# A change to a kernel

A Trainium2 kernel in Tile for eight cores. Each change is traced through the code before it is run; then its result is given, and at the end why.

## The inputs

From the reference program:

~~~python
kernel_name = 'mk_macaron_d1_jaxref_r4_75b678'
_drawn_inputs = setup_float32
def setup_float32(seed: int=0):
    np.random.seed(seed)
    _w = jnp.asarray
    def _L0_attn_setup():
        import jax, jax.numpy as jnp
        import numpy as np
        D_MODEL = 256
        D_K = 256
        B = 4
        T = 512
        key = jax.random.key(0)
        k_x, k_q, k_k, k_v = jax.random.split(key, 4)
        s = 1.0 / np.sqrt(D_MODEL)
        return {'x': jax.random.normal(k_x, (B, T, D_MODEL), dtype=jnp.float32), 'Wq': jax.random.normal(k_q, (D_MODEL, D_K), dtype=jnp.float32) * s, 'Wk': jax.random.normal(k_k, (D_MODEL, D_K), dtype=jnp.float32) * s, 'Wv': jax.random.normal(k_v, (D_MODEL, D_K), dtype=jnp.float32) * s}
    _L0_attn_in = _L0_attn_setup()
    def _L0_ffn_setup():
        import jax, jax.numpy as jnp
        import numpy as np
        BLOCK = 16
        _GRID = jnp.array([0.0, 0.5, 1.0, 1.5, 2.0, 3.0, 4.0, 6.0], dtype=jnp.float32)
        _MID = jnp.array([0.25, 0.75, 1.25, 1.75, 2.5, 3.5, 5.0], dtype=jnp.float32)
        def fp4_quant_dequant(x):
            shape = x.shape
            xb = x.reshape(shape[:-1] + (shape[-1] // BLOCK, BLOCK))
            scale = jnp.max(jnp.abs(xb), axis=-1, keepdims=True) / 6.0
            scale = jnp.maximum(scale, jnp.float32(1e-12))
            xn = xb / scale
            idx = jnp.searchsorted(_MID, jnp.abs(xn))
            q = _GRID[idx] * jnp.sign(xn) * scale
            return q.reshape(shape)
        def fp4_linear(x, w):
            xq = fp4_quant_dequant(x)
            wq = fp4_quant_dequant(w)
            return jnp.einsum('bsk,nk->bsn', xq, wq)
        key = jax.random.key(0)
        k1, k2, k3, k4 = jax.random.split(key, 4)
        H, I = (256, 704)
        x = jax.random.normal(k1, (4, 1024, H), dtype=jnp.float32)
        w_gate = jax.random.normal(k2, (I, H), dtype=jnp.float32) * 0.02
        w_up = jax.random.normal(k3, (I, H), dtype=jnp.float32) * 0.02
        w_down = jax.random.normal(k4, (H, I), dtype=jnp.float32) * 0.02
        return {'x': x, 'w_gate': w_gate, 'w_up': w_up, 'w_down': w_down}
    _L0_ffn_in = _L0_ffn_setup()
    _d = {'L0_attn_x': _L0_attn_in['x'], 'L0_attn_Wq': _L0_attn_in['Wq'], 'L0_attn_Wk': _L0_attn_in['Wk'], 'L0_attn_Wv': _L0_attn_in['Wv'], 'L0_ffn_w_gate': _L0_ffn_in['w_gate'], 'L0_ffn_w_up': _L0_ffn_in['w_up'], 'L0_ffn_w_down': _L0_ffn_in['w_down']}
    _x0 = _d['L0_attn_x']
    _d['L0_attn_x'] = jax.random.normal(jax.random.fold_in(jax.random.key(0), 1), (4, 2048, 256), dtype=_x0.dtype)
    del _x0
    return _d
def setup_float32(seed=0):
    import zlib
    import numpy as np
    out = dict(_drawn_inputs(seed))
    spreads = {}
    factors = {}
    for name, (base, spread) in spreads.items():
        noise = np.random.default_rng([zlib.crc32(name.encode()), seed]).standard_normal(out[name].shape)
        drawn = base * np.exp(spread * noise) if base else spread * noise
        out[name] = jnp.asarray(drawn.astype(out[name].dtype))
    for name, factor in factors.items():
        out[name] = (out[name] * factor).astype(out[name].dtype)
    return out
def setup_inputs():
    return {k: jnp.asarray(v).astype(jnp.bfloat16) for k, v in setup_float32(0).items()}
~~~

## The kernel

This version passes the check below.

~~~python
import numpy as np
import concourse.bass as bass
from concourse import mybir
from concourse.masks import make_identity
F32 = mybir.dt.float32
BF = mybir.dt.bfloat16
F16 = mybir.dt.float16
I16 = mybir.dt.int16
ALU = mybir.AluOpType
ACTF = mybir.ActivationFunctionType
AX = mybir.AxisListType
NT = 8
NU = 4
D = 256
I = 704
NB_X = 16
NB_H = 44
SHIFT = 16384.0
C6 = SHIFT / 6.0
FLOOR = 1e-12 * SHIFT
EPS = 1e-5
GROUPS = [list(range(8))]
def input_shard_spec():
    return {
        "L0_attn_x": (("core_a", "core_b"), None, None),
        "L0_ffn_w_gate": (("core_a", "core_b", "hbm"), None),
        "L0_ffn_w_up": (("core_a", "core_b", "hbm"), None),
        "L0_ffn_w_down": (("core_a", "core_b", "hbm"), None),
    }
def kernel(tc, ins, outs):
    nc = tc.nc
    x = ins["L0_attn_x"]
    out = outs[0]
    with (
        tc.sbuf_pool(name="const", bufs=1) as cp,
        tc.sbuf_pool(name="keep", bufs=1) as kp,
        tc.sbuf_pool(name="work", bufs=3) as wp,
        tc.psum_pool(name="pg", bufs=2) as pg,
        tc.psum_pool(name="pu", bufs=2) as pu,
        tc.psum_pool(name="ptp", bufs=2) as ptp,
        tc.psum_pool(name="pacc", bufs=2) as pacc,
        nc.allow_low_precision(reason="bf16 operands"),
    ):
        pid = nc.partition_id()
        par = pid % 2
        pair = pid // 2
        xin = kp.tile([128, NT, D], BF, name="xin")
        wgu_my = cp.tile([128, 2, 2, 88], BF, name="wgu_my")
        wgu = cp.tile([128, 4, 8, 88], BF, name="wgu")
        wd_my = cp.tile([128, 6, 32], BF, name="wd_my")
        wd = cp.tile([128, 6, 8, 32], BF, name="wd")
        kall = [kp.tile([128, 8, 2, 2, 128], BF, name=f"kall{t}") for t in range(NU)]
        oall = [kp.tile([128, 8, D], BF, name=f"oall{t}") for t in range(NT)]
        kmine = [kp.tile([128, 2, 2, 128], BF, name=f"kmine{t}") for t in range(NU)]
        kpair = [kp.tile([128, 2, 2, 2, 128], BF, name=f"kpair{t}") for t in range(NU)]
        omine = [kp.tile([128, D], BF, name=f"omine{t}") for t in range(NT)]
        x1 = [kp.tile([128, D], F32, name=f"x1_{t}") for t in range(NT)]
        x2 = [kp.tile([128, D], F32, name=f"x2_{t}") for t in range(NT)]
        qT = [kp.tile([128, 2, 128], BF, name=f"qT{t}") for t in range(NT)]
        vv = [kp.tile([128, 2, D + 1], BF, name=f"vv{t}") for t in range(NT)]
        wgu_raw = cp.tile([88, 2, D], BF, name="wgu_raw")
        for g, nm in enumerate(("L0_ffn_w_gate", "L0_ffn_w_up")):
            (nc.scalar, nc.sync)[g].dma_start(out=wgu_raw[:, g, :], in_=ins[nm][:, :])
        xr = x[0, :, :].rearrange("(i h p) d -> h p i d", h=2, p=128)
        for c in range(2):
            nc.sync.dma_start(
                out=xin[:, 4 * c:4 * c + 4, :],
                in_=xr[bass.ds(par, 1), :, 4 * c:4 * c + 4, :].rearrange("o p i d -> (o p) i d"),
            )
        wd_raw = cp.tile([32, I], BF, name="wd_raw")
        nc.scalar.dma_start(out=wd_raw[:], in_=ins["L0_ffn_w_down"][:, :])
        wqkv = cp.tile([128, 3, 2, D], BF, name="wqkv")
        for w_, nm in enumerate(("L0_attn_Wq", "L0_attn_Wk", "L0_attn_Wv")):
            nc.sync.dma_start(out=wqkv[:, w_], in_=ins[nm][:, :].rearrange("(c p) k -> p c k", p=128))
        tri = np.triu(np.ones((128, 128), np.float32))
        m0 = np.concatenate([tri, np.zeros((128, 128), np.float32)], 1)
        m1 = np.concatenate([np.ones((128, 128), np.float32), tri], 1)
        mtab = nc.inline_tensor(np.stack([m0, m1]).astype(np.float32), name="masktab")
        mask = cp.tile([128, 2, 128], BF, name="mask")
        nc.gpsimd.dma_start(
            out=mask[:].rearrange("p a b -> p (a b)"),
            in_=mtab[bass.ds(par, 1), :, :].rearrange("o p f -> (o p) f"),
        )
        ident = cp.tile([128, 128], BF, name="ident")
        make_identity(nc, ident[:])
        pwe = cp.tile([128, 2], F32, name="pwe")
        nc.gpsimd.memset(pwe[:], -0.5)
        for t in range(NT):
            nc.gpsimd.memset(vv[t][:, :, D:D + 1], 1.0)
        nc.gpsimd.memset(wd_my[0:64, 5, :], 0.0)
        def rnd(v, n, eng_add):
            w = wp.tile(list(v.shape), F16, name=f"rnd_a{n}", bufs=1)
            q = wp.tile(list(v.shape), F16, name=f"rnd_q{n}", bufs=1)
            if eng_add is nc.gpsimd:
                nc.gpsimd.tensor_scalar(out=w[:].bitcast(I16), in0=v[:].bitcast(I16), scalar1=1.0,
                                        scalar2=255.0, op0=ALU.mult, op1=ALU.add)
            else:
                nc.vector.tensor_scalar(out=w[:].bitcast(I16), in0=v[:].bitcast(I16), scalar1=255.0,
                                        scalar2=None, op0=ALU.add)
            nc.vector.tensor_scalar(out=q[:].bitcast(I16), in0=w[:].bitcast(I16), scalar1=-512,
                                    scalar2=None, op0=ALU.bitwise_and)
            return q
        def quant_weight(raw, dq, np_, ng, nb, half):
            n = ng * nb
            am = wp.tile([np_, n], F32, name="w_am")
            s = wp.tile([np_, n], F32, name="w_s")
            r = wp.tile([np_, n], F32, name="w_r")
            v = wp.tile([np_, ng * nb * 16], F16, name=f"w_v{nb}", bufs=1)
            nc.vector.tensor_reduce(out=am[:], in_=raw.rearrange("p g (b j) -> p (g b) j", j=16),
                                    op=ALU.max, axis=AX.X, apply_absolute_value=True)
            nc.vector.tensor_scalar(out=s[:], in0=am[:], scalar1=C6, scalar2=FLOOR, op0=ALU.mult, op1=ALU.max)
            nc.vector.reciprocal(out=r[:], in_=s[:])
            for g in range(ng):
                sl = slice(g * nb, (g + 1) * nb)
                ev = slice(g * nb * 16, (g + 1) * nb * 16)
                nc.vector.tensor_tensor(
                    out=v[:, ev].rearrange("p (j b) -> p j b", j=16),
                    in0=raw[:, g, :].rearrange("p (b j) -> p j b", j=16),
                    in1=r[:, sl].unsqueeze(1).broadcast_to([np_, 16, nb]), op=ALU.mult)
            q = rnd(v, f"w{nb}", nc.vector)
            if half:
                nc.vector.tensor_scalar(out=s[:], in0=s[:], scalar1=0.5, scalar2=None, op0=ALU.mult)
            for g in range(ng):
                sl = slice(g * nb, (g + 1) * nb)
                ev = slice(g * nb * 16, (g + 1) * nb * 16)
                nc.vector.tensor_tensor(
                    out=dq[:, g, :].rearrange("p (j b) -> p j b", j=16),
                    in0=q[:, ev].rearrange("p (j b) -> p j b", j=16),
                    in1=s[:, sl].unsqueeze(1).broadcast_to([np_, 16, nb]), op=ALU.mult)
        with tc.collective(
            replica_groups=GROUPS,
            shared_outs=[wgu[:], wd[:], *[k[:] for k in kall], *[o[:] for o in oall]],
            sems=2 + NU + NT,
        ) as cc:
            sem = cc.sems
            wgu_dq = cp.tile([88, 2, D], BF, name="wgu_dq")
            quant_weight(wgu_raw[:], wgu_dq[:], 88, 2, NB_X, False)
            tp = ptp.tile([128, 4, 88], BF, name="tp")
            for g in range(2):
                for c in range(2):
                    nc.tensor.transpose(tp[:, 2 * g + c, :], wgu_dq[:, g, c * 128:(c + 1) * 128], ident[:88, :88])
            nc.scalar.copy(out=wgu_my[:].rearrange("p g c n -> p (g c) n"), in_=tp[:])
            inc = cc.remote_dma_broadcast_einops(
                wgu[:], wgu_my[:].rearrange("p g c n -> p (g c) n"), remote_sem=sem[0], repeat="R p k n -> S p k R n")
            cc.wait_inc(sem[0], inc, acquire=[wgu[:]])
            wd_dq = cp.tile([32, 1, I], BF, name="wd_dq")
            quant_weight(wd_raw[:].unsqueeze(1), wd_dq[:], 32, 1, NB_H, True)
            tp = ptp.tile([128, 6, 32], BF, name="tp")
            for c in range(6):
                lo = c * 128 if c < 5 else I - 128
                nc.tensor.transpose(tp[:, c, :], wd_dq[:, 0, lo:lo + 128], ident[:32, :32])
            nc.scalar.copy(out=wd_my[:, :5, :], in_=tp[:, :5, :])
            nc.scalar.copy(out=wd_my[64:128, 5, :], in_=tp[64:128, 5, :])
            inc = cc.remote_dma_broadcast_einops(
                wd[:], wd_my[:], remote_sem=sem[1], repeat="R p k n -> S p k R n")
            cc.wait_inc(sem[1], inc, acquire=[wd[:]])
            wT = cp.tile([128, 2, 2, D], BF, name="wT")
            for w_ in range(2):
                tp = ptp.tile([128, 2, D], BF, name="tp")
                for c in range(2):
                    for k in range(2):
                        nc.tensor.transpose(tp[:, k, c * 128:(c + 1) * 128],
                                            wqkv[:, w_, c, k * 128:(k + 1) * 128], ident[:])
                nc.scalar.copy(out=wT[:, w_], in_=tp[:])
            amat = cp.tile([128, 2, D], BF, name="amat")
            acc = pacc.tile([128, 2, D], F32, name="acc")
            for c in range(2):
                for k in range(2):
                    nc.tensor.matmul(acc[:, c, :], lhsT=wT[:, 0, k, c * 128:(c + 1) * 128], rhs=wT[:, 1, k, :],
                                     start=(k == 0), stop=(k == 1))
            nc.scalar.copy(out=amat[:], in_=acc[:])
            def stats(n, srcs, tag):
                st = wp.tile([128, n, 6], F32, name=f"st{tag}")
                mv = wp.tile([128, n, 2], F32, name=f"mv{tag}")
                ve = wp.tile([128, n], F32, name=f"ve{tag}")
                rs = wp.tile([128, n], F32, name=f"rs{tag}")
                nm = wp.tile([128, n], F32, name=f"nm{tag}")
                for i in range(n):
                    nc.vector.bn_stats(out=st[:, i, :], in_=srcs[i])
                for i in range(n):
                    nc.vector.bn_aggr(out=mv[:, i, :], in_=st[:, i, :])
                nc.gpsimd.tensor_scalar(out=ve[:], in0=mv[:, :, 1], scalar1=EPS, scalar2=None, op0=ALU.add)
                nc.gpsimd.tensor_tensor(out=rs[:], in0=ve[:], in1=pwe[:, :n], op=ALU.pow)
                nc.vector.scalar_tensor_tensor(out=nm[:], in0=mv[:, :, 0], scalar=-1.0, in1=rs[:],
                                               op0=ALU.mult, op1=ALU.mult)
                return rs, nm
            def fp4(src, n, nb, tag):
                w = nb * 16
                am = wp.tile([128, n, nb], F32, name=f"{tag}_am")
                s = wp.tile([128, n, nb], BF, name=f"{tag}_s")
                r = wp.tile([128, n, nb], BF, name=f"{tag}_r")
                v = wp.tile([128, n, w], F16, name=f"{tag}_v", bufs=2)
                a = wp.tile([128, n, w], F16, name=f"{tag}_a", bufs=2)
                q = wp.tile([128, n, w], F16, name=f"{tag}_q", bufs=2)
                dq = wp.tile([128, n, w], BF, name=f"{tag}_dq", bufs=2)
                v4 = lambda t: t[:].rearrange("p n (j b) -> p n j b", j=16)
                nc.vector.tensor_reduce(out=am[:], in_=src[:].rearrange("p n (j b) -> p n b j", j=16),
                                        op=ALU.max, axis=AX.X, apply_absolute_value=True)
                nc.vector.tensor_scalar(out=s[:], in0=am[:], scalar1=C6, scalar2=FLOOR, op0=ALU.mult, op1=ALU.max)
                nc.vector.reciprocal(out=r[:], in_=s[:])
                nc.vector.tensor_tensor(out=v4(v), in0=v4(src),
                                        in1=r[:].unsqueeze(2).broadcast_to([128, n, 16, nb]), op=ALU.mult)
                for i in range(n):
                    nc.gpsimd.tensor_scalar(out=a[:, i].bitcast(I16), in0=v[:, i].bitcast(I16), scalar1=1.0,
                                            scalar2=255.0, op0=ALU.mult, op1=ALU.add)
                    nc.vector.tensor_scalar(out=q[:, i].bitcast(I16), in0=a[:, i].bitcast(I16), scalar1=-512,
                                            scalar2=None, op0=ALU.bitwise_and)
                    nc.gpsimd.tensor_tensor(
                        out=dq[:, i].rearrange("p (j b) -> p j b", j=16),
                        in0=q[:, i].rearrange("p (j b) -> p j b", j=16),
                        in1=s[:, i].unsqueeze(1).broadcast_to([128, 16, nb]), op=ALU.mult)
                return dq
            class Unit:
                def __init__(self, first, ts):
                    self.first, self.ts, self.n = first, ts, len(ts)
                def src(self, i):
                    return xin[:, self.ts[i], :] if self.first else x2[self.ts[i]][:]
                def a(self):
                    n = self.n
                    rs, nm = stats(n, [self.src(i) for i in range(n)], "f")
                    xc = wp.tile([128, n, D], BF, name="xc")
                    for i in range(n):
                        nc.scalar.activation(xc[:, i].rearrange("p (j b) -> p b j", j=16),
                                             self.src(i).rearrange("p (b j) -> p b j", j=16), ACTF.Identity,
                                             bias=nm[:, i:i + 1], scale=rs[:, i:i + 1])
                    self.xq = fp4(xc, n, NB_X, "x")
                def b(self):
                    self.xT = []
                    for i in range(self.n):
                        tp = ptp.tile([128, 2, 128], BF, name="tp")
                        for c in range(2):
                            nc.tensor.transpose(tp[:, c, :], self.xq[:, i, c * 128:(c + 1) * 128], ident[:])
                        xT = wp.tile([128, 2, 128], BF, name="xT", bufs=6)
                        nc.scalar.copy(out=xT[:], in_=tp[:])
                        self.xT.append(xT)
                def c(self):
                    self.silus = []
                    self.hb = wp.tile([128, self.n, I], BF, name="hb", bufs=2)
                    for i in range(self.n):
                        for hf in range(2):
                            g = pg.tile([128, 512], F32, name="g")
                            u = pu.tile([128, 512], F32, name="u")
                            for w_, dst in ((0, g), (1, u)):
                                for c in range(2):
                                    nc.tensor.matmul(
                                        dst[:, :352], lhsT=self.xT[i][:, c, :],
                                        rhs=wgu[:, 2 * w_ + c].rearrange("p r n -> p (r n)")
                                        .rearrange("p (b j) -> p j b", j=16)[:, 8 * hf:8 * hf + 8, :],
                                        start=(c == 0), stop=(c == 1))
                            sg = wp.tile([128, 352], BF, name="sg")
                            self.silus.append(nc.scalar.activation(sg[:], g[:, :352], ACTF.Silu))
                            nc.vector.tensor_tensor(out=self.hb[:, i, 352 * hf:352 * hf + 352], in0=u[:, :352],
                                                    in1=sg[:], op=ALU.mult)
                def d(self):
                    self.hq = fp4(self.hb, self.n, NB_H, "h")
                def e(self):
                    for i, t in enumerate(self.ts):
                        tp = ptp.tile([128, 6, 128], BF, name="tp")
                        for c in range(6):
                            lo = c * 128 if c < 5 else I - 128
                            nc.tensor.transpose(tp[:, c, :], self.hq[:, i, lo:lo + 128], ident[:])
                        hT = wp.tile([128, 6, 128], BF, name="hT")
                        nc.scalar.copy(out=hT[:], in_=tp[:])
                        acc = pacc.tile([128, 2 * D], F32, name="acc")
                        for c in range(6):
                            nc.tensor.matmul(acc[:, :D], lhsT=hT[:, c, :], rhs=wd[:, c, :, :],
                                             start=(c == 0), stop=(c == 5 and not self.first))
                        if self.first:
                            nc.tensor.matmul(acc[:, :D], lhsT=ident[:], rhs=xin[:, t, :], start=False, stop=True)
                            nc.scalar.copy(out=x1[t][:], in_=acc[:, :D])
                        else:
                            nc.vector.tensor_tensor(out=omine[t][:], in0=acc[:, :D], in1=x2[t][:], op=ALU.add)
                            store(t)
            def prep_attn(u):
                ts = (2 * u, 2 * u + 1)
                rs, nm = stats(2, [x1[t][:] for t in ts], "p")
                xn = wp.tile([128, 2, D], BF, name="xn")
                for i, t in enumerate(ts):
                    nc.scalar.activation(xn[:, i], x1[t][:], ACTF.Identity, bias=nm[:, i:i + 1], scale=rs[:, i:i + 1])
                    tp = ptp.tile([128, 2, 128], BF, name="tp")
                    for c in range(2):
                        nc.tensor.transpose(tp[:, c, :], xn[:, i, c * 128:(c + 1) * 128], ident[:])
                    nc.scalar.copy(out=kmine[u][:, i], in_=tp[:])
                inc = cc.remote_dma_broadcast_einops(
                    kall[u][:].rearrange("p r i c n -> p r (i c n)"), kmine[u][:].rearrange("p i c n -> p (i c n)"),
                    remote_sem=sem[2 + u], repeat="R p n -> S p R n")
                cc.wait_inc(sem[2 + u], inc, acquire=[kall[u][:]])
                nc.sync.dma_start(
                    out=kpair[u][:].rearrange("p h i c n -> p h (i c n)"),
                    in_=kall[u][:].rearrange("p (b h) i c n -> p b h (i c n)", h=2)[:, bass.ds(pair, 1), :, :]
                    .rearrange("p o h m -> p (o h) m"))
                for i, t in enumerate(ts):
                    acc = pacc.tile([128, 2, 128], F32, name="acc")
                    for e in range(2):
                        for c in range(2):
                            nc.tensor.matmul(acc[:, e, :], lhsT=amat[:, c, e * 128:(e + 1) * 128],
                                             rhs=kmine[u][:, i, c, :], start=(c == 0), stop=(c == 1))
                    nc.scalar.copy(out=qT[t][:], in_=acc[:])
            def values(u):
                for i in range(2):
                    t = 2 * u + i
                    acc = pacc.tile([128, 2, D], F32, name="acc")
                    for hh in range(2):
                        for c in range(2):
                            nc.tensor.matmul(acc[:, hh, :], lhsT=kpair[u][:, hh, i, c, :], rhs=wqkv[:, 2, c, :],
                                             start=(c == 0), stop=(c == 1))
                    nc.scalar.copy(out=vv[t][:, :, :D], in_=acc[:])
            def attend(t):
                exps = []
                nkb = 2 * t + 2
                o = pacc.tile([128, 2 * D], F32, name="acc")
                for g0 in range(0, nkb, 4):
                    n = min(4, nkb - g0)
                    pool, nm = ((pg, "g"), (pu, "u"))[(g0 // 4) % 2]
                    s = pool.tile([128, 4, 128], F32, name=nm)
                    for j in range(n):
                        kb = g0 + j
                        for c in range(2):
                            nc.tensor.matmul(s[:, j, :], lhsT=kpair[kb // 4][:, kb % 2, (kb // 2) % 2, c, :],
                                             rhs=qT[t][:, c, :], start=(c == 0), stop=(c == 1))
                    pT = wp.tile([128, 4, 128], BF, name="pT")
                    exps.append(nc.scalar.activation(pT[:, :n, :], s[:, :n, :], ACTF.Exp, scale=1.0 / 16.0))
                    if g0 + n == nkb:
                        nc.gpsimd.tensor_tensor(out=pT[:, n - 2:n, :], in0=pT[:, n - 2:n, :], in1=mask[:], op=ALU.mult)
                    for j in range(n):
                        kb = g0 + j
                        nc.tensor.matmul(o[:, :D + 1], lhsT=pT[:, j, :], rhs=vv[kb // 2][:, kb % 2, :],
                                         start=(kb == 0), stop=(kb == nkb - 1))
                rl = wp.tile([128, 1], F32, name="rl")
                nc.vector.reciprocal(out=rl[:], in_=o[:, D:D + 1])
                nc.vector.scalar_tensor_tensor(out=x2[t][:], in0=o[:, :D], scalar=rl[:], in1=x1[t][:],
                                               op0=ALU.mult, op1=ALU.add)
                return exps
            def store(t):
                inc = cc.remote_dma_broadcast_einops(
                    oall[t][:], omine[t][:], remote_sem=sem[2 + NU + t], repeat="R p n -> S p R n")
                cc.wait_inc(sem[2 + NU + t], inc, acquire=[oall[t][:]])
                ov = out[:, :, :].rearrange("b (t h p) d -> t p b h d", h=2, p=128)
                for h in range(2):
                    nc.sync.dma_start(out=ov[t][:, :, h, :],
                                      in_=oall[t][:].rearrange("p (b h) d -> p b h d", h=2)[:, :, h, :])
            def after(later, earlier):
                for l in later:
                    for e in earlier:
                        tc.add_manual_dep(
                            l.ins if hasattr(l, "ins") and not isinstance(l, mybir.Instruction) else l,
                            (e.ins if hasattr(e, "ins") and not isinstance(e, mybir.Instruction) else e).name,
                            mybir.DependencyInfo(mybir.DependencyClass.NoSync, mybir.DependencyReason.DATA),
                            reason="activation table grouping")
            units = [Unit(True, (2 * u, 2 * u + 1)) for u in range(NU)] + \
                    [Unit(False, (2 * u, 2 * u + 1)) for u in range(NU)]
            attn_at = {3: (0, 1, 2, 3), 5: (4, 5), 6: (6, 7)}
            units[0].a()
            units[0].b()
            for s_ in range(2 * NU + 1):
                exps = []
                if s_ > 0:
                    units[s_ - 1].e()
                    if s_ - 1 < NU:
                        prep_attn(s_ - 1)
                for t in attn_at.get(s_, ()):
                    exps += attend(t)
                after(exps, units[s_ - 1].silus if s_ else [])
                if s_ < 2 * NU:
                    units[s_].c()
                    after(units[s_].silus, exps)
                    units[s_].d()
                if s_ + 1 < 2 * NU:
                    units[s_ + 1].a()
                    units[s_ + 1].b()
                if 0 < s_ <= NU:
                    values(s_ - 1)
~~~

## The check

Each version is built for the chip and then run in the instruction-level simulator with its race detector on. The run must end, and the outputs must be finite and agree with the reference within bounds. A version can fail by a data race, a semaphore race, a deadlock, NaN or inf, wrong values, a read of memory that it has not written, or a refusal by the build. The simulator fills memory that was never written with NaN and refuses most reads of bytes that still belong to an earlier tile. Tile gives a tile its slot at its first write; tiles of one tag take their slots in the order in which the code first writes them, while other ready work may be reordered; a deadlock over slots is found when the kernel is built.

## Change 1, to the kernel above

~~~diff
--- before.py
+++ after.py
@@ -35,15 +35,26 @@
         tc.sbuf_pool(name="const", bufs=1) as cp,
         tc.sbuf_pool(name="keep", bufs=1) as kp,
         tc.sbuf_pool(name="work", bufs=3) as wp,
-        tc.psum_pool(name="pg", bufs=2) as pg,
-        tc.psum_pool(name="pu", bufs=2) as pu,
-        tc.psum_pool(name="ptp", bufs=2) as ptp,
-        tc.psum_pool(name="pacc", bufs=2) as pacc,
+        tc.psum_pool(name="ps", bufs=1) as ps,
         nc.allow_low_precision(reason="bf16 operands"),
     ):
         pid = nc.partition_id()
         par = pid % 2
         pair = pid // 2
+        bank = [ps.tile([128, 512], F32, name=f"bank{i}") for i in range(8)]
+        def ring(views):
+            state = [0]
+            def take():
+                v = views[state[0] % len(views)]
+                state[0] += 1
+                return v
+            return take
+        take_g = ring([bank[i][:, :] for i in (0, 1)])
+        take_u = ring([bank[i][:, :] for i in (2, 3)])
+        take_tph = ring([bank[i][:, :384].bitcast(BF) for i in (4, 5)])
+        take_tpx = ring([bank[i][:, 384:].bitcast(BF) for i in (4, 5)])
+        take_acc = ring([bank[i][:, 256 * h:256 * h + 256] for h in (0, 1) for i in (6, 7)])
+        take_o = ring([bank[i][:, :D + 1] for i in (6, 7)])
         xin = kp.tile([128, NT, D], BF, name="xin")
         wgu_my = cp.tile([128, 2, 2, 88], BF, name="wgu_my")
         wgu = cp.tile([128, 4, 8, 88], BF, name="wgu")
@@ -135,17 +146,17 @@
             sem = cc.sems
             wgu_dq = cp.tile([88, 2, D], BF, name="wgu_dq")
             quant_weight(wgu_raw[:], wgu_dq[:], 88, 2, NB_X, False)
-            tp = ptp.tile([128, 4, 88], BF, name="tp")
+            tp = take_tph()[:, :352].rearrange("p (c n) -> p c n", c=4)
             for g in range(2):
                 for c in range(2):
                     nc.tensor.transpose(tp[:, 2 * g + c, :], wgu_dq[:, g, c * 128:(c + 1) * 128], ident[:88, :88])
-            nc.scalar.copy(out=wgu_my[:].rearrange("p g c n -> p (g c) n"), in_=tp[:])
+            nc.scalar.copy(out=wgu_my[:].rearrange("p g c n -> p (g c) n"), in_=tp)
             inc = cc.remote_dma_broadcast_einops(
                 wgu[:], wgu_my[:].rearrange("p g c n -> p (g c) n"), remote_sem=sem[0], repeat="R p k n -> S p k R n")
             cc.wait_inc(sem[0], inc, acquire=[wgu[:]])
             wd_dq = cp.tile([32, 1, I], BF, name="wd_dq")
             quant_weight(wd_raw[:].unsqueeze(1), wd_dq[:], 32, 1, NB_H, True)
-            tp = ptp.tile([128, 6, 32], BF, name="tp")
+            tp = take_tph()[:, :192].rearrange("p (c n) -> p c n", c=6)
             for c in range(6):
                 lo = c * 128 if c < 5 else I - 128
                 nc.tensor.transpose(tp[:, c, :], wd_dq[:, 0, lo:lo + 128], ident[:32, :32])
@@ -156,19 +167,19 @@
             cc.wait_inc(sem[1], inc, acquire=[wd[:]])
             wT = cp.tile([128, 2, 2, D], BF, name="wT")
             for w_ in range(2):
-                tp = ptp.tile([128, 2, D], BF, name="tp")
+                tp = take_tph()[:, :512].rearrange("p (c n) -> p c n", c=2)
                 for c in range(2):
                     for k in range(2):
                         nc.tensor.transpose(tp[:, k, c * 128:(c + 1) * 128],
                                             wqkv[:, w_, c, k * 128:(k + 1) * 128], ident[:])
-                nc.scalar.copy(out=wT[:, w_], in_=tp[:])
+                nc.scalar.copy(out=wT[:, w_], in_=tp)
             amat = cp.tile([128, 2, D], BF, name="amat")
-            acc = pacc.tile([128, 2, D], F32, name="acc")
             for c in range(2):
+                acc = take_acc()
                 for k in range(2):
-                    nc.tensor.matmul(acc[:, c, :], lhsT=wT[:, 0, k, c * 128:(c + 1) * 128], rhs=wT[:, 1, k, :],
+                    nc.tensor.matmul(acc, lhsT=wT[:, 0, k, c * 128:(c + 1) * 128], rhs=wT[:, 1, k, :],
                                      start=(k == 0), stop=(k == 1))
-            nc.scalar.copy(out=amat[:], in_=acc[:])
+                nc.scalar.copy(out=amat[:, c], in_=acc)
             def stats(n, srcs, tag):
                 st = wp.tile([128, n, 6], F32, name=f"st{tag}")
                 mv = wp.tile([128, n, 2], F32, name=f"mv{tag}")
@@ -218,7 +229,7 @@
                 def a(self):
                     n = self.n
                     rs, nm = stats(n, [self.src(i) for i in range(n)], "f")
-                    xc = wp.tile([128, n, D], BF, name="xc")
+                    xc = wp.tile([128, n, D], BF, name="xc", bufs=3)
                     for i in range(n):
                         nc.scalar.activation(xc[:, i].rearrange("p (j b) -> p b j", j=16),
                                              self.src(i).rearrange("p (b j) -> p b j", j=16), ACTF.Identity,
@@ -227,19 +238,19 @@
                 def b(self):
                     self.xT = []
                     for i in range(self.n):
-                        tp = ptp.tile([128, 2, 128], BF, name="tp")
+                        tp = take_tpx().rearrange("p (c n) -> p c n", c=2)
                         for c in range(2):
                             nc.tensor.transpose(tp[:, c, :], self.xq[:, i, c * 128:(c + 1) * 128], ident[:])
                         xT = wp.tile([128, 2, 128], BF, name="xT", bufs=6)
-                        nc.scalar.copy(out=xT[:], in_=tp[:])
+                        nc.scalar.copy(out=xT[:], in_=tp)
                         self.xT.append(xT)
                 def c(self):
                     self.silus = []
                     self.hb = wp.tile([128, self.n, I], BF, name="hb", bufs=2)
                     for i in range(self.n):
                         for hf in range(2):
-                            g = pg.tile([128, 512], F32, name="g")
-                            u = pu.tile([128, 512], F32, name="u")
+                            g = take_g()
+                            u = take_u()
                             for w_, dst in ((0, g), (1, u)):
                                 for c in range(2):
                                     nc.tensor.matmul(
@@ -255,21 +266,21 @@
                     self.hq = fp4(self.hb, self.n, NB_H, "h")
                 def e(self):
                     for i, t in enumerate(self.ts):
-                        tp = ptp.tile([128, 6, 128], BF, name="tp")
+                        tp = take_tph().rearrange("p (c n) -> p c n", c=6)
                         for c in range(6):
                             lo = c * 128 if c < 5 else I - 128
                             nc.tensor.transpose(tp[:, c, :], self.hq[:, i, lo:lo + 128], ident[:])
                         hT = wp.tile([128, 6, 128], BF, name="hT")
-                        nc.scalar.copy(out=hT[:], in_=tp[:])
-                        acc = pacc.tile([128, 2 * D], F32, name="acc")
+                        nc.scalar.copy(out=hT[:], in_=tp)
+                        acc = take_acc()
                         for c in range(6):
-                            nc.tensor.matmul(acc[:, :D], lhsT=hT[:, c, :], rhs=wd[:, c, :, :],
+                            nc.tensor.matmul(acc, lhsT=hT[:, c, :], rhs=wd[:, c, :, :],
                                              start=(c == 0), stop=(c == 5 and not self.first))
                         if self.first:
-                            nc.tensor.matmul(acc[:, :D], lhsT=ident[:], rhs=xin[:, t, :], start=False, stop=True)
-                            nc.scalar.copy(out=x1[t][:], in_=acc[:, :D])
+                            nc.tensor.matmul(acc, lhsT=ident[:], rhs=xin[:, t, :], start=False, stop=True)
+                            nc.scalar.copy(out=x1[t][:], in_=acc)
                         else:
-                            nc.vector.tensor_tensor(out=omine[t][:], in0=acc[:, :D], in1=x2[t][:], op=ALU.add)
+                            nc.vector.tensor_tensor(out=omine[t][:], in0=acc, in1=x2[t][:], op=ALU.add)
                             store(t)
             def prep_attn(u):
                 ts = (2 * u, 2 * u + 1)
@@ -277,10 +288,10 @@
                 xn = wp.tile([128, 2, D], BF, name="xn")
                 for i, t in enumerate(ts):
                     nc.scalar.activation(xn[:, i], x1[t][:], ACTF.Identity, bias=nm[:, i:i + 1], scale=rs[:, i:i + 1])
-                    tp = ptp.tile([128, 2, 128], BF, name="tp")
+                    tp = take_tpx().rearrange("p (c n) -> p c n", c=2)
                     for c in range(2):
                         nc.tensor.transpose(tp[:, c, :], xn[:, i, c * 128:(c + 1) * 128], ident[:])
-                    nc.scalar.copy(out=kmine[u][:, i], in_=tp[:])
+                    nc.scalar.copy(out=kmine[u][:, i], in_=tp)
                 inc = cc.remote_dma_broadcast_einops(
                     kall[u][:].rearrange("p r i c n -> p r (i c n)"), kmine[u][:].rearrange("p i c n -> p (i c n)"),
                     remote_sem=sem[2 + u], repeat="R p n -> S p R n")
@@ -290,29 +301,28 @@
                     in_=kall[u][:].rearrange("p (b h) i c n -> p b h (i c n)", h=2)[:, bass.ds(pair, 1), :, :]
                     .rearrange("p o h m -> p (o h) m"))
                 for i, t in enumerate(ts):
-                    acc = pacc.tile([128, 2, 128], F32, name="acc")
+                    acc = take_acc().rearrange("p (e n) -> p e n", e=2)
                     for e in range(2):
                         for c in range(2):
                             nc.tensor.matmul(acc[:, e, :], lhsT=amat[:, c, e * 128:(e + 1) * 128],
                                              rhs=kmine[u][:, i, c, :], start=(c == 0), stop=(c == 1))
-                    nc.scalar.copy(out=qT[t][:], in_=acc[:])
+                    nc.scalar.copy(out=qT[t][:], in_=acc)
             def values(u):
                 for i in range(2):
                     t = 2 * u + i
-                    acc = pacc.tile([128, 2, D], F32, name="acc")
                     for hh in range(2):
+                        acc = take_acc()
                         for c in range(2):
-                            nc.tensor.matmul(acc[:, hh, :], lhsT=kpair[u][:, hh, i, c, :], rhs=wqkv[:, 2, c, :],
+                            nc.tensor.matmul(acc, lhsT=kpair[u][:, hh, i, c, :], rhs=wqkv[:, 2, c, :],
                                              start=(c == 0), stop=(c == 1))
-                    nc.scalar.copy(out=vv[t][:, :, :D], in_=acc[:])
+                        nc.scalar.copy(out=vv[t][:, hh, :D], in_=acc)
             def attend(t):
                 exps = []
                 nkb = 2 * t + 2
-                o = pacc.tile([128, 2 * D], F32, name="acc")
+                o = take_o()
                 for g0 in range(0, nkb, 4):
                     n = min(4, nkb - g0)
-                    pool, nm = ((pg, "g"), (pu, "u"))[(g0 // 4) % 2]
-                    s = pool.tile([128, 4, 128], F32, name=nm)
+                    s = (take_g, take_u)[(g0 // 4) % 2]().rearrange("p (j q) -> p j q", j=4)
                     for j in range(n):
                         kb = g0 + j
                         for c in range(2):
@@ -350,23 +360,27 @@
             units = [Unit(True, (2 * u, 2 * u + 1)) for u in range(NU)] + \
                     [Unit(False, (2 * u, 2 * u + 1)) for u in range(NU)]
             attn_at = {3: (0, 1, 2, 3), 5: (4, 5), 6: (6, 7)}
-            units[0].a()
-            units[0].b()
+            for u in range(NU):
+                units[u].a()
+                if u == 0:
+                    units[u].b()
             for s_ in range(2 * NU + 1):
                 exps = []
-                if s_ > 0:
-                    units[s_ - 1].e()
-                    if s_ - 1 < NU:
-                        prep_attn(s_ - 1)
                 for t in attn_at.get(s_, ()):
                     exps += attend(t)
                 after(exps, units[s_ - 1].silus if s_ else [])
+                if NU <= s_ + 1 < 2 * NU:
+                    units[s_ + 1].a()
                 if s_ < 2 * NU:
                     units[s_].c()
                     after(units[s_].silus, exps)
+                if s_ > 0:
+                    units[s_ - 1].e()
+                if s_ < 2 * NU:
                     units[s_].d()
                 if s_ + 1 < 2 * NU:
-                    units[s_ + 1].a()
                     units[s_ + 1].b()
                 if 0 < s_ <= NU:
-                    values(s_ - 1)
+                    prep_attn(s_ - 1)
+                if 1 < s_ <= NU + 1:
+                    values(s_ - 2)
~~~

### Trace

1. Hunks in order.
   - Pools: four PSUM pools become eight persistent F32 tiles `bank0..7`, with rings: g 0-1, u 2-3, tph/tpx in 4-5, acc/o in 6-7.
   - Weights: `tp` comes from `take_tph`; `amat` uses two `take_acc` views and two copies.
   - `a`: `xc` gets `bufs=3`, equal to the pool's value.
   - `b`, `c`, `e`, `prep_attn`: ring views replace tiles.
   - `values`: one acc view and one copy per `hh`.
   - `attend`: `take_o` plus g/u views.
   - Main loop: `a()` of units 0-3 is hoisted; `e` moves after `c`; `prep_attn` moves to the end of a step; `values(s_ - 1)` becomes `values(s_ - 2)` under `1 < s_ <= NU + 1`. `attn_at` is unchanged.

2. Space and views. Eight tiles of 512 F32 are 2 KiB each, so 8 × 2 KiB = 16 KiB per partition, exactly PSUM. `[:, :384].bitcast(BF)` gives 768 bf16, which is 6 × 128. `[:, 384:]` gives 128 F32, or 256 bf16, which is 2 × 128. The weight uses take 352, 192 and 512 of the 768. The acc views are 256 F32, fitting D. The o view is 257 F32. All views lie inside one bank, and this closes on the arithmetic.

3. Could sharing banks 4-5 between tph and tpx clear something that matters? The Trainium skill's PSUM page says a transpose of 2-byte elements overwrites and clears the bank's bits. Nothing accumulates in banks 4-5: both views are only transpose targets followed by `nc.scalar.copy`. Runs are of 32, 88 or 128 bf16, of even length and starting on word boundaries. The bit clearing is harmless here.

4. Could two accumulation groups be open in bank 6 or 7? The acc ring goes (6, low), (7, low), (6, high), (7, high). A second `start` in the same bank × quadrant would clear an open group's bits. In `e`, the c = 0..5 group plus the `ident` matmul is contiguous in code. In `prep_attn`, group e=0 ends at c=1 before e=1 begins. In `attend`, `o` stays open over all key blocks, but inside it only g/u views are taken. The low half awaiting its copy loses bits, not data, when the high half starts. One persistent tensor per bank also puts the ScalarE read and the later PE write of that bank under bank-level dependencies, and same-engine PE writes keep queue order. So the groups remain separate.

5. Does the `o` view overlap acc data still needed? `take_o` covers columns 0..256, so it touches column 256 of the high half. Both are views of the same tile `bank6` or `bank7`, so the read of an earlier acc is ordered before the `o` write. `rl` and `x2[t]` read `o` before the next writer by the same tracking. This closes.

6. Do the hoisted `a()` calls lock the slots of `x_dq` (`bufs=2`)? Unit 0 takes slot 0, unit 1 slot 1, unit 2 slot 0 after `units[0].b()`, and unit 3 slot 1 after `units[1].b()`, which comes at the end of s_=0. Does unit 1's `b` need anything of unit 3? It needs unit 1's dq, `ident`, a tpx view last used by weights or unit 0, and an `xT` slot (third and fourth of six). None depends on unit 3, and other ready work may move ahead. No cycle follows. Unit 4's dq at s_=3 wants slot 0, which `units[2].b()` frees at s_=1. `x_v`, `x_a` and `x_q` are consumed inside `fp4`, and `xc` unit 3 waits only on unit 0's `fp4`.

7. Slots of `hb` and `h_dq`, both `bufs=2`: s_=1 runs c(1), e(0), d(1). `hb` of c(2) needs d(0), already issued at s_=0. `h_dq` of d(2) needs e(0), issued at s_=1. `xT` (6) holds at most unit s_ and unit s_+1. No cycle.

8. The new schedule, written out:
   - s_=0: c(0), d(0), b(1).
   - s_=1: c(1), e(0), d(1), b(2), prep_attn(0). `1 < 1` is false, so no values.
   - s_=2: c(2), e(1), d(2), b(3), prep_attn(1), values(0).
   - s_=3: attend(0), attend(1), attend(2), attend(3), then a(4), c(3), e(2), d(3), b(4), prep_attn(2), values(1).
   - s_=4: a(5), c(4), e(3), d(4), b(5), prep_attn(3), values(2).
   - s_=5: attend(4), attend(5), and values(3) at its end.
   - s_=6: attend(6), attend(7).

9. Are the operands of the s_=3 attention written? `x1[0..3]` come from e(0), e(1). `qT[0..3]` and `kpair[0..1]` come from prep_attn(0) and (1). These hold. The value operand is `rhs=vv[kb // 2][:, kb % 2, :]`. For t=0, kb is 0..1, so `vv[0]`. For t=1, kb is 0..3, so `vv[0]`, `vv[1]`. Both were filled by values(0), since `t = 2 * u + i`. For t=2, nkb = 6 and kb = 4, 5 read `vv[2]`. For t=3, nkb = 8 and kb = 4..7 read `vv[2]` and `vv[3]`.

10. Who writes `vv[2]` before that? The only writers of `vv` are the early `nc.gpsimd.memset(vv[t][:, :, D:D + 1], 1.0)`, which sets column 256, and `nc.scalar.copy(out=vv[t][:, hh, :D], in_=acc)` in `values(1)`. With `values(s_ - 2)`, values(1) occurs at s_=3, last in the body, after all four attends. In the earlier version `values(s_ - 1)` ran values(1) at s_=2. Can scheduling lift the copy above the reads? The traced order is read, then write, so it becomes write-after-read, and the copy is held behind the matmuls. Columns 0..255 of `vv[2]` and `vv[3]` are therefore never written when read, on every schedule.

11. What does the read return? `vv` sits in `keep` with `bufs=1` and its own name, allocated by the memset of column 256, so its bytes belong to this tile and no earlier tile is there. The partial write gives the tile a slot, so a tile-level "no writer" condition is not met. The simulator's fill there is NaN. The matmul multiplies `pT` by NaN, and zeros of the mask do not remove it. `o[:, :D]` becomes NaN for t=2. `rl` stays finite, since column 256 is 1.0. `x2[2] = o * rl + x1[2]` is NaN.

12. Remaining attention steps: s_=5 with t=4, 5 reads up to `vv[5]`, from values(2) at s_=4, with `qT` and `kpair[2]` from prep_attn(2) at s_=3. s_=6 with t=6, 7 reads `vv[7]`, from values(3) at s_=5. a(4) reads `x2[0..1]`, a(5) `x2[2..3]`, a(6) `x2[4..5]`, a(7) `x2[6..7]`, each after its attend. These close, but a(5) takes the NaN of `x2[2]` on to output.

13. The activation edges: exps at s_=3 follow c(2)'s silus, and c(3)'s silus follow the exps. No exp depends on c(3). No semaphore index changed: `sem[2 + u]` and `sem[2 + NU + t]` are each still used once.

14. Weighing: PSUM packing, slots and semaphores hold. One fault is certain on every schedule: attend(2) and attend(3) consume `vv[2]` and `vv[3]` before values(1) fills them. Its cause is a never-written read. Because the tile is partly written and owns its bytes, the likely form is NaN in the attention matmul rather than a refused read. The forecast is NaN, with the refused read second.

Verdict before the run: it produces NaN or inf (chance of passing: 3 in 100).

### Result

The version read memory that it had not written, or went out of bounds.

~~~text
concourse.bass_interp.WorkerFailure: Worker process crashed during simulation: 2 (exit code 1), 4 (exit code 1), 6 (exit code 1)
Worker 2 raised RuntimeError: Attempt to read data for sbuf tensor vv2_180 (id: 65) accessed memory that's partially uninitialized
(The other workers' errors are in this exception's `raised`, and on stderr.)
~~~

## Trying a fix

Step 10 found it: the message's `vv2_180` is `vv[2]`, read while only column 256 is set, hence "partially uninitialized"; workers 2, 4 and 6 report an error. `vv[3]` has the same gap. Moving attends 2 and 3 to step 4 keeps the delayed `values`.

~~~diff
--- before.py
+++ after.py
@@ -360,5 +360,5 @@
             units = [Unit(True, (2 * u, 2 * u + 1)) for u in range(NU)] + \
                     [Unit(False, (2 * u, 2 * u + 1)) for u in range(NU)]
-            attn_at = {3: (0, 1, 2, 3), 5: (4, 5), 6: (6, 7)}
+            attn_at = {3: (0, 1), 4: (2, 3), 5: (4, 5), 6: (6, 7)}
             for u in range(NU):
                 units[u].a()
~~~

`values(1)` at step 3 now precedes attends 2 and 3 at step 4, and `a(5)` follows them there, so `x2[2]` and `x2[3]` are ready. Step 3 needs only `vv[0]` and `vv[1]`. No tile, ring or semaphore is added. The remaining risk is a fault hidden behind the stop, chiefly in accumulation groups sharing banks 6 and 7; their code order argues against it. Chance of passing: 85 in 100.

The patched version passed the check.

The patched version passed in the simulator and was not run on a chip. The patch cures the fault: `vv[0]` to `vv[3]` are written before attends 2 and 3 read them. It gives up those two attends at s_=3 and spreads the Exp groups over four steps instead of three. Restoring `values(s_ - 1)` after `prep_attn` is another place to mend, not run. The shared banks were not tested alone.

## Why change 1 failed

The deciding rule comes from the message and the stated check: a matmul's read that covers unwritten bytes is refused before NaN can spread. Before the change, `values(s_ - 1)` ran at s_=2, ahead of these attends.

A chip would be harmed: by the code, the matmul takes leftover SBUF bytes as V, and `x2[2]` and `x2[3]` come out wrong (not run).

The trace in hindsight. The cause was right, but the form of failure was forecast wrongly: NaN was put ahead of the refused read. Steps 9 and 10 decided it.

Step 11 is false at "`o[:, :D]` becomes NaN for t=2": the partly unwritten tile was refused at the read. Step 12's "a(5) takes the NaN of `x2[2]` on to output" and step 14's "rather than a refused read" fall with it. Step 6 is false in a detail at "a tpx view last used by weights or unit 0": the weight transposes take only `take_tph` views, in the same banks, and its conclusion does not turn on this.

Step 4 took code order as the order of matmul groups in banks 6 and 7, and Tile gives two TensorE accesses to one bank of one tile queue order, which is enough here. The patched version keeps those views and passes in the simulator, so the code order gave right values there. The trace named no second fault, and the run showed none.

To carry over. When a software-pipelined loop delays a producer by one step, list producer and consumer per step with tile indices, and check the first consumer of each index. A memset of one column does not make the rest of the tile written, and this simulator refuses a matmul's read of that rest instead of passing NaN on.
